# A change to a kernel

A Trainium2 kernel in raw Bass. Each change is traced through the code before it is run; then its result is given, and at the end why.

## The inputs

The reference program's inputs, by name, type and shape:

~~~text
L0_attn_a_X: float32 [8, 256, 128]
L0_attn_a_Wq: float32 [128, 256]
L0_attn_a_Wk: float32 [128, 256]
L0_attn_a_Wv: float32 [128, 256]
L0_attn_a_Wo: float32 [256, 128]
L0_attn_a_lambda_q1: float32 [16, 8]
L0_attn_a_lambda_k1: float32 [16, 8]
L0_attn_a_lambda_q2: float32 [16, 8]
L0_attn_a_lambda_k2: float32 [16, 8]
L0_attn_a_rms_scale: float32 [16]
L0_attn_b_Wq: float32 [128, 128]
L0_attn_b_Wk: float32 [128, 128]
L0_attn_b_Wv: float32 [128, 128]
L0_attn_b_Wo: float32 [128, 128]
L0_ffn_fc1_A: float32 [32, 128, 64]
L0_ffn_fc1_B: float32 [32, 64, 512]
L0_ffn_fc2_A: float32 [32, 512, 64]
L0_ffn_fc2_B: float32 [32, 64, 128]
L0_ffn_fc1_logits: float32 [32]
L0_ffn_fc2_logits: float32 [32]
~~~

## The kernel

This version passes the check below. Parts that the changes do not touch are left out, as marked.

~~~python
from contextlib import ExitStack
import numpy as np
import concourse.bass as bass
from concourse import mybir
F32 = mybir.dt.float32
BF16 = mybir.dt.bfloat16
I32 = mybir.dt.int32
ALU = mybir.AluOpType
ACT = mybir.ActivationFunctionType
AX = mybir.AxisListType.X
P = 128
SEQS, SEQ, D = 8, 256, 128
# ... lines 13 to 15 left out
HEADS, DH = 16, 8
DV = 2 * DH
# ... lines 18 to 27 left out
SCALE = float(1.0 / np.sqrt(DH))
# ... lines 29 to 36 left out
SROWS = TERMS * DH
# ... lines 38 to 54 left out
def hybrid_kernel(nc, X, Wq, Wk, Wv, Wo, lq1, lk1, lq2, lk2, rms_scale, bWq, bWk, bWv, bWo,
# ... lines 56 to 59 left out
    with ExitStack() as ctx:
        def sb(name, shape, dt=F32):
            return ctx.enter_context(nc.sbuf_tensor(name, shape, dt))
        def sem(name):
            return ctx.enter_context(nc.semaphore(name))
# ... lines 65 to 80 left out
        wqkv = sb("wqkv", [P, 3, 2 * D])
        wqk = sb("wqk", [P, 2, 2, P])
        wo_raw = sb("wo_raw", [P, 2, D])
        wo = sb("wo", [P, 2, D])
        rms_col = sb("rms_col", [P, 1])
        wb_raw = sb("wb_raw", [P, 4, D])
        wbT = sb("wbT", [P, 4, D])
        lam_in = sb("lam_in", [P, 4, HEADS * DH])
        lam_prod = sb("lam_prod", [P, 2, HEADS * DH])
        lam_sum = sb("lam_sum", [P, 2, HEADS])
        lam_exp = sb("lam_exp", [P, 2, HEADS])
        lam = sb("lam", [P, HEADS])
        logits = sb("logits", [P, 2, PRIMS])
        lg_negmax = sb("lg_negmax", [P, 2])
        lg_exp = sb("lg_exp", [P, 2, PRIMS])
        lg_sum = sb("lg_sum", [P, 2])
        lg_inv = sb("lg_inv", [P, 2])
        mix = sb("mix", [P, 2, PRIMS])
        mix_col = sb("mix_col", [P, 2, KR])
        w1 = sb("w1", [P, F])
        w2 = sb("w2", [P, FCH, D])
        values = sb("values", [P, TILES, HEADS, DV + 1])
        xn1 = sb("xn1", [P, 2, TPS, D])
        xnT1 = sb("xnT1", [P, 2, SEQ])
        qk_parts = sb("qk_parts_sb", [P, 2, 2, COMPS, SEQ], BF16)
        qk_rest = sb("qk_rest", [P, 2, 2, 512])
        a1T = sb("a1T", [P, KR, P])
        a2T = sb("a2T", [P, 4, F])
        stacks = sb("stacks", [P, 4, 2, HMAPS, SEQ], BF16)
        arena = sb("arena", [P, 20992])
        def carve(at, shape, dt=F32, parts=P):
            n = int(np.prod(shape))
            words = n if dt == F32 else n // 2
            ap = arena[0:parts, at:at + words]
            if dt != F32:
                ap = ap.bitcast(dt)
            names = "abcdef"[:len(shape)]
            if len(shape) > 1:
                ap = ap.rearrange(f"p ({' '.join(names)}) -> p {' '.join(names)}",
                                  **{k: s for k, s in zip(names[1:], shape[1:])})
            return ap, at + words
        a1, at = carve(0, (PRIMS * R,))
        b1, at = carve(at, (KR, F))
        a2, at = carve(at, (FCH, PRIMS, R))
        b2, at = carve(at, (KR, D))
        vaug, at = carve(0, (2, TPS, HEADS, DV + 1))
        rowmax, at = carve(at, (2, TPS, GMAPS))
        shift, at = carve(at, (2, SHIFT_ROWS, SEQ), BF16, GMAPS)
        probs, at = carve(at, (PROBS, BANKS_U, 512))
        ot_sb, at = carve(at, (2, SEQ))
        o_sb, at = carve(at, (2, TPS, MAPS, DV + 1))
        rden, at = carve(at, (TPS, MAPS))
        rden2, at = carve(at, (TPS, HEADS))
        o1, at = carve(at, (TPS, HEADS, DV))
        o2, at = carve(at, (TPS, HEADS, DV))
        o_n, at = carve(at, (TPS, HEADS, DV))
        msum, at = carve(at, (TPS * HEADS,))
        mrms, at = carve(at, (TPS * HEADS,))
        oT, at = carve(at, (TPS, 2, P))
        def part_of(u, side, part):
            return qk_parts[:, u, :, (Q_COMP, K_COMP)[side][part], :]
        def halves(ap):
            return ap.rearrange("p (h t) -> p h t", h=2)
        def stack_rows(slot, side, half, n):
            return stacks[TILE_ROWS * half:TILE_ROWS * half + n, slot, side]
        junk_columns = iter(range(16))
        def load_log_exp(act):
            nc.scalar.preload_act_table_set("natural_log_exp_and_others")
        def load_table(act, function):
            column = next(junk_columns)
            nc.scalar.activation(junk[:, column:column + 1], eps[:], function)
        def fill_ones(slot, filled):
            pair = float(np.array([0x3F803F80], np.uint32).view(np.float32)[0])
            k = stacks[:, slot, 1].rearrange("p m t -> p (m t)").bitcast(F32)
            nc.gpsimd.memset(k, pair).then_inc(filled, 1)
        x_in = [sem(f"x_in{i}") for i in range(4)]
        w_in = sem("w_in")
        tick_pool, tick_dve = sem("tick_pool"), sem("tick_dve")
        small_in, logits_in = sem("small_in"), sem("logits_in")
        rms_in = sem("rms_in")
        fc1_a_in, fc2_b_in = sem("fc1_a_in"), sem("fc2_b_in")
        fc1_b_in = [sem(f"fc1_b_in{i}") for i in range(4)]
        fc2_a_in = [sem(f"fc2_a_in{i}") for i in range(4)]
        consts = sem("consts")
        stacks_filled = sem("stacks_filled")
        eps_done = sem("eps_done")
        log_done = sem("log_done")
        stats_done = sem("stats_done")
        moments_done = sem("moments_done")
        rstd_done = sem("rstd_done")
        xn_done = sem("xn_done")
        xT_done = sem("xT_done")
        xnT_done = sem("xnT_done")
        proj_done = sem("proj_done")
        wqk_done = sem("wqk_done")
        high_done = sem("high_done")
        rest_done = sem("rest_done")
        mid_done = sem("mid_done")
        low_done = sem("low_done")
        v_done = sem("v_done")
        parts_out = [sem(f"parts_out{i}") for i in range(2)]
        stack_in = [sem(f"stack_in{i}") for i in range(4)]
        s_lg = sem("s_lg")
        s_lge = sem("s_lge")
        s_mix = sem("s_mix")
        lam_mul = sem("lam_mul")
        s_lam = sem("s_lam")
        s_lame = sem("s_lame")
        wbT_ps = sem("wbT_ps")
        wbT_done = sem("wbT_done")
        wo_done = sem("wo_done")
        fT_ps = sem("fT_ps")
        fT_done = sem("fT_done")
        fT_done_act = sem("fT_done_act")
        acc_done = sem("acc_done")
        w12_done = sem("w12_done")
        def load_stack(eng, g, slot):
            half = slot % 2
            seq = g // 2
            row = GMAPS * SEQ
            whole = parts_dram[seq, half]
            for w, (q_at, k_at) in enumerate(WINDOWS):
                for h in range(2):
                    src = bass.AP(whole.tensor, whole.offset + q_at * P * SEQ + h * HMAPS * SEQ,
                                  [[row, 2 * DH], [(k_at - q_at) * P * SEQ, 2], [1, HMAPS * SEQ]])
                    first = TILE_ROWS * h + 2 * DH * w
                    eng.dma_start(stacks[first:first + 2 * DH, slot].rearrange("p s m t -> p s (m t)"), src)\
                       .then_inc(stack_in[slot], 16)
        def carry_wait(eng, tick):
            eng.sem_inc(tick, 1)
        def token_moments(dve, tick, tile, n, stats_sem, aggr_sem, k, first=0, at=0):
            if past(k):
                dve.wait_ge(aggr_sem, first + 2 * k)
            carry_wait(dve, tick)
            for t in range(n):
                last = nc.vector.bn_stats(stats[:, at + t, :], xs[:, tile + t, :])
            last.then_inc(stats_sem, 1)
            dve.wait_ge(stats_sem, k + 1)
            carry_wait(dve, tick)
            for t in range(n):
                last = nc.vector.bn_aggr(moments_new[:, at + t, :], stats[:, at + t, :])
            last.then_inc(aggr_sem, 1)
            dve.wait_ge(aggr_sem, first + 2 * k + 1)
            nc.vector.tensor_scalar(moments[:, bass.ds(tile, n), :], moments_new[:, at:at + n, :], 1.0, None,
                                    op0=ALU.mult).then_inc(aggr_sem, 1)
        FGROUPS = 4 + KR
        X_BANK, PROJ_BANKS, ACC_BANK, FT_BANK = 0, (1, 2, 3, 7), 4, 5
        FACTORS = (((0, 1), ()), ((2,), (0,)), ((3,), (1,)), ((), (2,)), ((4, 5), (3,)), ((6, 7, 8), (4, 5, 6)),
                   ((9, 10, 11), (7, 8, 9)), ((12, 13), (10, 11)),
                   ((14, 15), (12, 13)), ((16,), (14,)), ((17,), (15,)), ((18,), (16,)), ((19,), (17,)), ((), (18, 19)))
        HEAD_SLOTS = len(FACTORS) - SEQS
        def proj_bank(b, i):
            return ps[:, PROJ_BANKS[(3 * b + i) % 4], :]
# ... lines 234 to 250 left out
                if i < 4:
                    dve.wait_ge(fT_ps, i + 1)
                    nc.vector.tensor_tensor(
                        a1T[:, 4 * i:4 * i + 4, :],
                        ps[:, FT_BANK + i % 2, :].rearrange("p (c d) -> p c d", c=4),
                        mix_col[:, 0, 4 * i:4 * i + 4].unsqueeze(2).to_broadcast([P, 4, P]),
                        op=ALU.mult).then_inc(fT_done, 1)
                elif not scaled_by_scalar(i):
                    dve.wait_ge(fT_ps, i + 1)
                    if i >= 8:
                        dve.wait_ge(acc_done, i - 3)
                    nc.vector.tensor_scalar(a2T[:, (i - 4) % 4, :], ps[:, FT_BANK + i % 2, :],
                                            mix_col[:, 1, i - 4:i - 3], None,
                                            op0=ALU.mult).then_inc(fT_done, 1)
        def factors_tensor(pe, slot):
            def factor_transposes(i):
                if i == 0:
                    pe.wait_ge(fc1_a_in, 16)
                if i >= 4 and i % 4 == 0:
                    pe.wait_ge(fc2_a_in[i // 4 - 1], 16 * FCH)
                if i >= 2:
                    scaled_wait(pe, i - 2)
                for j in range(4):
                    if i < 4:
                        c = 4 * i + j
                        src = a1[:, c * P:(c + 1) * P]
                    else:
                        src = a2[:, j, 2 * (i - 4):2 * (i - 3)].rearrange("p k r -> p (k r)")
                    last = nc.tensor.transpose(ps[:, FT_BANK + i % 2, j * P:(j + 1) * P], src, ident[:])
                last.then_inc(fT_ps, 1)
            def factor_products(i):
                if i < 4:
                    pe.wait_ge(fc1_b_in[i], 16)
                if i == 4:
                    pe.wait_ge(fc2_b_in, 16)
                    pe.wait_ge(w12_done, 1)
                scaled_wait(pe, i)
                for j in range(4):
                    if i < 4:
                        c = 4 * i + j
                        last = nc.tensor.matmul(ps[:, ACC_BANK, :], a1T[:, c, :], b1[:, c, :],
                                                start=(c == 0), stop=(c == KR - 1))
                    else:
                        c = i - 4
                        last = nc.tensor.matmul(ps[:, ACC_BANK, j * P:(j + 1) * P], a2T[:, c % 4, j * P:(j + 1) * P],
                                                b2[:, c, :], start=(c == 0 and j == 0),
                                                stop=(c == KR - 1), skip_group_check=True)
                last.then_inc(acc_done, 1)
            ahead, behind = FACTORS[slot]
            for n in range(max(len(ahead), len(behind))):
                if n < len(behind):
                    factor_products(behind[n])
                if n < len(ahead):
                    factor_transposes(ahead[n])
        def project_sync(sp):
            sp.dma_start(xs[:, 0:4, :], x_tiles[:, 0:4, :]).then_inc(x_in[0], 16)
            for i, w in enumerate((Wq, Wk, Wv)):
                sp.dma_start(wqkv[:, i, :], w).then_inc(w_in, 16)
            for i in range(1, 4):
                sp.dma_start(xs[:, 4 * i:4 * i + 4, :], x_tiles[:, 4 * i:4 * i + 4, :]).then_inc(x_in[i], 16)
            sp.dma_start(a1, fc1_A.rearrange("k d r -> d k r")).then_inc(fc1_a_in, 16)
            for i, w in enumerate((fc1_logits, fc2_logits)):
                sp.dma_start(logits[:, i, :], w.partition_broadcast(P)).then_inc(logits_in, 16)
            def load_fc1_b(quarter):
                c = KR // 4 * quarter
                sp.dma_start(b1[:, c:c + KR // 4], fc1_B.rearrange("k r f -> (k r) f")
                             .rearrange("(c p) f -> p c f", p=P)[:, c:c + KR // 4])\
                  .then_inc(fc1_b_in[quarter], 16)
            def load_fc2_a(quarter):
                c = slice(PRIMS // 4 * quarter, PRIMS // 4 * (quarter + 1))
                for j in range(FCH):
                    sp.dma_start(a2[:, j, c], fc2_A[c, j * P:(j + 1) * P].rearrange("k p r -> p k r"))\
# ... lines 323 to 337 stand in the diff
                    sp.dma_start(parts_dram[b, half, 0:COMPS].rearrange("c p t -> p c t"),
# ... lines 339 to 359 stand in the diff
            pool.wait_ge(consts, 1)
            nc.gpsimd.affine_select(out=ident[:], in_=ident[:], compare_op=ALU.not_equal, fill=1.0,
                                    base=0, pattern=[[-1, P]], channel_multiplier=1).then_inc(consts, 1)
            nc.gpsimd.memset(upto[:], 1.0)
            nc.gpsimd.memset(ones[:], 1.0)
            nc.gpsimd.memset(future[:], 0.0)
            nc.gpsimd.memset(future_bf[:], 0.0).then_inc(consts, 1)
            pool.wait_ge(consts, 3)
            nc.gpsimd.affine_select(out=upto[:], in_=upto[:], compare_op=ALU.is_ge, fill=0.0,
                                    base=0, pattern=[[1, P]], channel_multiplier=-1).then_inc(consts, 1)
            nc.gpsimd.affine_select(out=future_bf[:], in_=future_bf[:], compare_op=ALU.is_ge, fill=NEG,
                                    base=0, pattern=[[0, 2], [-1, P]], channel_multiplier=1)
            nc.gpsimd.affine_select(out=future[:], in_=future[:], compare_op=ALU.is_ge, fill=NEG,
                                    base=0, pattern=[[-1, P]], channel_multiplier=1).then_inc(consts, 1)
            nc.gpsimd.tensor_copy(ident_bf[:], ident[:]).then_inc(consts, 1)
            nc.gpsimd.memset(values[:, :, :, DV], 1.0)
            for slot in range(4):
                fill_ones(slot, stacks_filled)
            for b in range(SEQS):
                for side in range(2):
                    pool.wait_ge(mid_done, 2 * b + side + 1)
                    nc.gpsimd.tensor_tensor(part_of(b % 2, side, 2), halves(qk_rest[:, b % 2, side, :]),
                                            part_of(b % 2, side, 1), op=ALU.subtract).then_inc(low_done, 1)
# ... lines 383 to 400 stand in the diff
            columns(0)
# ... lines 402 to 407 stand in the diff
                    act.wait_ge(proj_done, 3 * b + side + 1)
                    nc.scalar.copy(part_of(b % 2, side, 0), halves(proj_bank(b, side))).then_inc(high_done, 1)
                act.wait_ge(proj_done, 3 * b + 3)
                for t in range(TPS):
                    last = nc.scalar.copy(values[:, TPS * b + t, :, 0:DV],
                                          proj_bank(b, 2)[:, t * 256:(t + 1) * 256]
                                          .rearrange("p (h d) -> p h d", h=HEADS))
                last.then_inc(v_done, 1)
                if b == 0:
                    for i in range(2):
                        act.wait_ge(s_lg, 2)
                        nc.scalar.activation(lg_exp[:, i, :], logits[:, i, :], ACT.Exp,
                                             bias=lg_negmax[:, i:i + 1],
                                             accum_out=lg_sum[:, i:i + 1]).then_inc(s_lge, 1)
                if b == 2:
                    act.wait_ge(s_lam, 2)
                    nc.scalar.activation(lam_exp[:], lam_sum[:], ACT.Exp).then_inc(s_lame, 1)
                if b == 4:
                    act.wait_ge(s_mix, 5)
                scale_factors_scalar(act, b)
            act.wait_ge(wbT_ps, 1)
            nc.scalar.copy(wbT[:].rearrange("p a b -> p (a b)"), ps[:, X_BANK, :]).then_inc(wbT_done, 1)
        def project_vector(dve):
            def first_moments(i):
                dve.wait_ge(x_in[i], 16)
                for t in range(4 * i, 4 * i + 4):
                    nc.vector.bn_stats(stats[:, t, :], xs[:, t, :]).then_inc(stats_done, 1)
                dve.wait_ge(stats_done, 4 * i + 4)
                for t in range(4 * i, 4 * i + 4):
                    nc.vector.bn_aggr(moments[:, t, :], stats[:, t, :]).then_inc(moments_done, 1)
            def rows(b):
                dve.wait_ge(rstd_done, b // 2 + 1)
                if b >= 2:
                    dve.wait_ge(xT_done, b - 1)
                for t in range(TPS):
                    tile = TPS * b + t
                    last = nc.vector.tensor_scalar(xn1[:, b % 2, t, :], xs[:, tile, :],
                                                   moments[:, tile, 0:1], rstd[:, tile:tile + 1],
                                                   op0=ALU.subtract, op1=ALU.mult)
                last.then_inc(xn_done, 1)
            def split(b):
                for side in range(2):
                    dve.wait_ge(high_done, 2 * b + side + 1)
                    if b >= 2:
                        dve.wait_ge(low_done, 2 * (b - 1))
                    nc.vector.tensor_tensor(
                        halves(qk_rest[:, b % 2, side, :]), halves(proj_bank(b, side)),
                        part_of(b % 2, side, 0), op=ALU.subtract).then_inc(rest_done, 1)
                for side in range(2):
                    dve.wait_ge(rest_done, 2 * b + side + 1)
                    nc.vector.tensor_copy(part_of(b % 2, side, 1), halves(qk_rest[:, b % 2, side, :]))\
# ... lines 459 to 468 stand in the diff
                                        negate=True).then_inc(s_lg, 1)
            def mixing_weights():
                dve.wait_ge(s_lge, 2)
                nc.vector.reciprocal(lg_inv[:], lg_sum[:]).then_inc(s_mix, 1)
                dve.wait_ge(s_mix, 1)
                for i in range(2):
                    nc.vector.tensor_scalar(mix[:, i, :], lg_exp[:, i, :], lg_inv[:, i:i + 1], None,
                                            op0=ALU.mult).then_inc(s_mix, 1)
                dve.wait_ge(s_mix, 3)
                for k in range(2):
                    half = slice(64 * k, 64 * k + 64)
                    nc.vector.tensor_copy(mix_col[half], mix[half].rearrange("p i (c k) -> p i c k", k=2)[:, :, :, k])\
                        .then_inc(s_mix, 1)
            def lambdas():
                dve.wait_ge(small_in, 16 * 9)
                for i in range(2):
                    nc.vector.tensor_tensor(lam_prod[:, i, :], lam_in[:, 2 * i, :], lam_in[:, 2 * i + 1, :],
                                            op=ALU.mult).then_inc(lam_mul, 1)
                for i in range(2):
                    dve.wait_ge(lam_mul, i + 1)
                    nc.vector.tensor_reduce(out=lam_sum[:, i, :],
                                            in_=lam_prod[:, i, :].rearrange("p (h d) -> p h d", d=DH),
                                            axis=AX, op=ALU.add).then_inc(s_lam, 1)
            def output_weights():
                dve.wait_ge(s_lame, 1)
                nc.vector.scalar_tensor_tensor(out=lam[:], in0=lam_exp[:, 0, :], scalar=LAMBDA_INIT,
                                               in1=lam_exp[:, 1, :], op0=ALU.add, op1=ALU.subtract)\
                    .then_inc(s_lam, 1)
                dve.wait_ge(rms_in, 16 * P // DV)
                nc.vector.tensor_scalar(wo[:], wo_raw[:], rms_col[:, 0:1], 1.0 - LAMBDA_INIT,
# ... lines 499 to 504 stand in the diff
                    mixing_weights()
                    dve.wait_ge(s_mix, 5)
                if b == 1:
                    lambdas()
                if b == 3:
                    output_weights()
                scale_factors_vector(dve, b)
                if b == 4:
                    dve.wait_ge(acc_done, 4)
                    nc.vector.tensor_copy(w1[:], ps[:, ACC_BANK, :]).then_inc(w12_done, 1)
        def project_tensor(pe):
            pe.wait_ge(consts, 2)
            pe.wait_ge(wqk_done, 2)
            def transposes(b):
                pe.wait_ge(xn_done, b + 1)
                for t in range(TPS):
                    last = nc.tensor.transpose(ps[:, X_BANK, t * P:(t + 1) * P], xn1[:, b % 2, t, :], ident[:])
                last.then_inc(xT_done, 1)
            def bank_free(b, i):
                n = 3 * b + i - 4
                if n >= 0:
                    if n % 3 == 2:
                        pe.wait_ge(v_done, n // 3 + 1)
                    else:
                        pe.wait_ge(rest_done, 2 * (n // 3) + n % 3 + 1)
            transposes(0)
            for b in range(SEQS):
                pe.wait_ge(xnT_done, b + 1)
                if b + 1 < SEQS:
                    transposes(b + 1)
                for side in range(2):
                    bank_free(b, side)
                    for c in range(2):
                        last = nc.tensor.matmul(proj_bank(b, side)[:, c * SEQ:(c + 1) * SEQ],
                                                wqk[:, side, c, :], xnT1[:, b % 2, :],
                                                start=True, stop=True)
                    last.then_inc(proj_done, 1)
                bank_free(b, 2)
                for t in range(TPS):
                    last = nc.tensor.matmul(proj_bank(b, 2)[:, t * 256:(t + 1) * 256],
                                            xnT1[:, b % 2, t * P:(t + 1) * P], wqkv[:, 2, :],
                                            start=True, stop=True)
                last.then_inc(proj_done, 1)
                factors_tensor(pe, b)
            pe.wait_ge(small_in, 16 * 9)
            for i in range(4):
                last = nc.tensor.transpose(ps[:, X_BANK, i * P:(i + 1) * P], wb_raw[:, i, :], ident[:])
            last.then_inc(wbT_ps, 1)
            pe.wait_ge(wbT_done, 1)
            pe.wait_ge(rest_done, 2 * SEQS)
            pe.wait_ge(v_done, SEQS)
        vaug_done = sem("vaug_done")
        cleared = sem("cleared")
        shift_in = [[sem(f"shift_in{i}{h}") for h in range(2)] for i in range(4)]
        scored = sem("scored")
        maxed = sem("maxed")
        maxT_done = sem("maxT_done")
        shift_hi = sem("shift_hi")
        shift_lo = sem("shift_lo")
        scoredT = sem("scoredT")
        exp_done = sem("exp_done")
        masked = sem("masked")
        pv_done = sem("pv_done")
        ot_copied = sem("ot_copied")
        ott_done = sem("ott_done")
        o_copied = sem("o_copied")
        rden_done = sem("rden_done")
        post = sem("post")
        sq_done = sem("sq_done")
        ms_raw = sem("ms_raw")
        ms_log = sem("ms_log")
        normed = sem("normed")
        nT_done = sem("nT_done")
        oT_done = sem("oT_done")
        oproj_done = sem("oproj_done")
        resid_done = sem("resid_done")
        st2_done = sem("st2_done")
        mom2_done = sem("mom2_done")
        root = sem("root")
        S_BANK, T_BANK, O_BANK, M_BANK = 0, 3, 5, 7
        TAIL = UPS + 1
        TAIL_OUT = L_OPT - UPS
        def turns(eng, emit, amid, head):
            for it in range(UNITS // SLOTS):
                for j in range(SLOTS):
                    emit(it, j)
                    if it == 0 and j <= HEAD_SLOTS:
                        head(j)
            for j in range(L_STAT - UPS + 1):
                amid(j)
                emit(UNITS // SLOTS, j)
        def unit(it, j, lag):
            return SLOTS * it + j - lag
        def group(it, j, lag):
            return (SLOTS // UPG) * it + (j - lag) // UPG
        def seq(it, j, lag):
            return (SLOTS // UPS) * it + (j - lag) // UPS
# ... lines 602 to 607 stand in the diff
                for h in range(2):
                    for part in range(SHIFT_ROWS):
                        row = TILE_ROWS * h + SROWS + part
# ... lines 611 to 618 stand in the diff
                    store_shift(g + 1, (k + 1) % 4)
                    sp.wait_ge(scoredT, BANKS_U * UPG * (g + 1))
                    load_stack(sp, g + 4, k)
            for g in range(GROUPS - 4, GROUPS - 1):
                store_shift(g + 1, (g + 1) % 4)
        def attend_gpsimd(pool, amid):
            def normalise(it, j):
                b = seq(it, j, L_NORM)
                if (j - L_NORM) % UPS == 0 and live(b, SEQS):
                    pool.wait_ge(root, FIRST + b + 1)
                    nc.gpsimd.tensor_tensor(
                        o_n.rearrange("p t h d -> p (t h) d"), o1.rearrange("p t h d -> p (t h) d"),
                        mrms.unsqueeze(2).to_broadcast([P, TPS * HEADS, DV]),
                        op=ALU.mult).then_inc(normed, 1)
            for started in (post, normed):
                pool.sem_inc(started, FIRST)
            def emit(it, j):
                n = unit(it, j, L_EXP)
                if live(n, UNITS):
                    r = (j - L_EXP) % PROBS
                    for s in range(BANKS_U):
                        pool.wait_ge(exp_done, BANKS_U * n + s + 1)
                        carry_wait(pool, tick_pool)
                        if s < 2:
                            diag = probs[:, r, s, :].rearrange("p (m q) -> p m q", m=2)[:, :, 0:P]
                        else:
                            diag = probs[:, r, s, :].rearrange("p (m q) -> p m q", m=UMAPS)
                        nc.gpsimd.affine_select(out=diag, in_=diag, compare_op=ALU.is_ge, fill=0.0, base=0,
                                                pattern=[[0, 2 if s < 2 else UMAPS], [1, P]],
                                                channel_multiplier=-1).then_inc(masked, 1)
                        if s == 1:
                            normalise(it, j)
                else:
                    normalise(it, j)
                b = seq(it, j, L_DEN)
                if (j - L_DEN) % UPS == 0 and live(b, SEQS):
                    v = (j - L_DEN) // UPS % 2
                    num = o_sb[:, v].rearrange("p t (h c) d -> p (t h) c d", c=2)
                    inv = rden.rearrange("p t (h c) -> p (t h) c", c=2)
                    pool.wait_ge(rden_done, b + 1)
                    if past(b):
                        pool.wait_ge(post, FIRST + 4 * b)
                        pool.wait_ge(normed, FIRST + b)
                    nc.gpsimd.tensor_tensor(rden2, rden.rearrange("p t (h c) -> p t h c", c=2)[:, :, :, 1],
                                            lam[:].unsqueeze(1).to_broadcast([P, TPS, HEADS]),
                                            op=ALU.mult).then_inc(post, 1)
                    nc.gpsimd.tensor_tensor(o1.rearrange("p t h d -> p (t h) d"), num[:, :, 0, 0:DV],
                                            inv[:, :, 0:1].to_broadcast([P, TPS * HEADS, DV]),
                                            op=ALU.mult).then_inc(post, 1)
                b = seq(it, j, L_DIFF)
                if (j - L_DIFF) % UPS == 0 and live(b, SEQS):
                    v = (j - L_DIFF) // UPS % 2
                    num = o_sb[:, v].rearrange("p t (h c) d -> p (t h) c d", c=2)
                    pool.wait_ge(post, FIRST + 4 * b + 1)
                    nc.gpsimd.tensor_tensor(
                        o2.rearrange("p t h d -> p (t h) d"), num[:, :, 1, 0:DV],
                        rden2.rearrange("p t h -> p (t h)").unsqueeze(2).to_broadcast([P, TPS * HEADS, DV]),
                        op=ALU.mult).then_inc(post, 1)
                    pool.wait_ge(post, FIRST + 4 * b + 3)
                    nc.gpsimd.tensor_tensor(o1, o1, o2, op=ALU.subtract).then_inc(post, 1)
            turns(pool, emit, amid, lambda slot: None)
        def attend_scalar(act, amid):
            def emit(it, j):
                n = unit(it, j, L_EXP)
                g = group(it, j, L_SHIFT)
                if live(n, UNITS):
                    r = (j - L_EXP) % PROBS
                    if past(n - PROBS + 1):
                        act.wait_ge(pv_done, n - PROBS + 1)
                    for s in range(BANKS_U):
                        act.wait_ge(scoredT, BANKS_U * n + s + 1)
                        bank = T_BANK + (j - L_EXP + s) % 2
# ... lines 691 to 703 left out
                if live(n, UNITS):
# ... lines 705 to 708 left out
                    nc.scalar.copy(ot_sb[:, r, :], ps[:, O_BANK + r, 0:SEQ]).then_inc(ot_copied, 1)
                n = unit(it, j, L_OT)
                if live(n, UNITS):
# ... lines 712 to 717 left out
                    nc.scalar.copy(o_sb[:, v, :, UMAPS * u:UMAPS * u + UMAPS, :],
                                   src[:, :, :, 0:DV + 1]).then_inc(o_copied, 1)
                columns(it, j)
                b = seq(it, j, L_VAUG)
                if (j - L_VAUG) % UPS == 0 and live(b, SEQS):
                    if past(b - 1):
                        act.wait_ge(pv_done, UPS * (b - 1))
                    nc.scalar.copy(vaug[:, (j - L_VAUG) // UPS % 2].rearrange("p t h d -> p t (h d)"),
# ... lines 726 to 745 left out
            def columns(it, j):
                b = seq(it, j, L_OPT)
                if (j - L_OPT) % UPS == 0 and live(b, SEQS):
                    act.wait_ge(nT_done, FIRST + b + 1)
                    nc.scalar.copy(oT.rearrange("p a b c -> p (a b c)"), ps[:, M_BANK, :])\
# ... lines 751 to 759 left out
            def head(slot):
                if slot < HEAD_SLOTS:
                    scale_factors_scalar(act, SEQS + slot)
                if slot == HEAD_SLOTS - 1:
                    act.wait_ge(acc_done, FGROUPS)
                    nc.scalar.copy(w2[:].rearrange("p a b -> p (a b)"), ps[:, ACC_BANK, :]).then_inc(w12_done, 1)
            turns(act, emit, amid, head)
        def attend_vector(dve, amid):
# ... lines 768 to 792 left out
            def emit(it, j):
# ... lines 794 to 818 left out
                if (j - L_DEN) % UPS == 0 and live(b, SEQS):
# ... lines 820 to 823 left out
                    nc.vector.reciprocal(rden, o_sb[:, v, :, :, DV]).then_inc(rden_done, 1)
# ... lines 825 to 835 left out
        def attend_tensor(pe, amid):
# ... lines 837 to 845 left out
            def scores(it, j, s, m):
# ... lines 847 to 849 left out
                q, k = (stack_rows(j // UPG % 4, side, half, SROWS) for side in range(2))
# ... lines 851 to 877 left out
            def shifted(it, j, s, m):
# ... lines 879 to 882 left out
                q, k = (stack_rows(jj // UPG % 4, side, half, XROWS) for side in range(2))
# ... lines 884 to 908 left out
            def weigh_values(it, j, t):
# ... lines 910 to 920 left out
                for m in range(UMAPS):
                    head = 2 * (jj % UPS) + m // 2
                    if t == 0:
                        nc.tensor.matmul(ps[32 * m:32 * m + DV + 1, O_BANK + r, 0:SEQ], vaug[:, v, 0, head, :],
                                         probs[:, p, m // 2, m % 2 * SEQ:m % 2 * SEQ + SEQ],
                                         start=True, stop=False, skip_group_check=True)
                    else:
                        last = nc.tensor.matmul(ps[32 * m:32 * m + DV + 1, O_BANK + r, P:SEQ],
# ... lines 929 to 1036 left out
        def feed_columns_scalar(act, S, k):
# ... lines 1038 to 1040 left out
            nc.scalar.copy(f_xnT[:, k % 2, :], ps[:, k % 2, :]).then_inc(S["xnT"], 1)
# ... lines 1042 to 1079 left out
        def feed_store_sync(sp):
            for k in range(TILES // BT):
                sp.wait_ge(F2["res"], k + 1)
                sp.dma_start(out_tiles[:, BT * k:BT * k + BT, :], xs[:, BT * k:BT * k + BT, :])\
                  .then_inc(F2["stored"], 16)
            sp.wait_ge(F2["stored"], 16 * TILES // BT)
        E1 = DH + 1
        EG = 3
# ... lines 1088 to 1113 left out
        def linear_gpsimd(pool, amid):
            pool.sem_inc(L["oraw"], FIRST)
            def emit(it, u):
                b, w = 2 * it + u - BACK, (u - BACK) % 2
                if live(b, SEQS):
# ... lines 1119 to 1121 left out
                    for t in range(TPS):
                        last = nc.gpsimd.tensor_tensor(
                            o[:, w, t, :].rearrange("p (h e) -> p e h", e=DH), nd[:, w, t, 0:DH, :],
                            inv[:, w, t, :].unsqueeze(1).to_broadcast([P, DH, HEADS]), op=ALU.mult)
# ... lines 1126 to 1131 left out
                if live(b, SEQS):
                    for t in range(TPS):
# ... lines 1134 to 1137 left out
                        kh = phi[:, w, t, D:2 * D].rearrange("p (h d) -> p h d", d=DH)
                        vh = vb[:, w, t, :].rearrange("p (h e) -> p e h", e=DH)
                        nc.gpsimd.tensor_tensor(
                            kv[:, w, t, 0:DH, :].rearrange("p e (h d) -> p e h d", d=DH),
                            kh.unsqueeze(1).to_broadcast([P, DH, HEADS, DH]),
                            vh.unsqueeze(3).to_broadcast([P, DH, HEADS, DH]), op=ALU.mult)\
                            .then_inc(L["kv"], 1)
                        nc.gpsimd.tensor_copy(kv[:, w, t, DH, :], phi[:, w, t, D:2 * D])\
                            .then_inc(L["kv"], 1)
            slots(pool, emit, amid)
        def linear_scalar(act, amid):
            def emit(it, u):
# ... lines 1150 to 1158 left out
                if live(b, SEQS):
                    for t in range(TPS):
# ... lines 1161 to 1167 left out
                        nc.scalar.copy(vb[:, w, t, :], ps[:, 1 + t, 2 * D:3 * D]).then_inc(L["v"], 1)
# ... lines 1169 to 1172 left out
                if live(b, SEQS):
# ... lines 1174 to 1176 left out
                    nc.scalar.copy(xnT[:, u, :], ps[:, 0, 0:TPS * P]).then_inc(L["xnT"], 1)
                b, w = 2 * it + u - BACK, (u - BACK) % 2
                if live(b, SEQS):
# ... lines 1180 to 1182 left out
                    nc.scalar.copy(oT_l[:, w, :], ps[:, 7, 0:TPS * P]).then_inc(L["oTs"], 1)
            slots(act, emit, amid)
        def linear_vector(dve, amid):
# ... lines 1186 to 1197 left out
            def sum_width(it, u, t):
                b, w = 2 * it + u - SUM, (u - SUM) % 2
                if live(b, SEQS):
# ... lines 1201 to 1203 left out
                    nc.vector.tensor_reduce(
                        out=nd[:, w, t].rearrange("p e h -> p (e h)"),
                        in_=prod[:, t].rearrange("p e (h d) -> p (e h) d", d=DH), axis=AX,
# ... lines 1207 to 1217 left out
            def emit(it, u):
# ... lines 1219 to 1228 left out
                if live(b, SEQS):
                    dve.wait_ge(L["nd"], TPS * (b + 1))
                    nc.vector.reciprocal(inv[:, w], nd[:, w, :, DH, :]).then_inc(L["inv"], 1)
# ... lines 1232 to 1240 left out
        def linear_tensor(pe, amid):
            pe.sem_inc(L["out"], FIRST)
            pe.sem_inc(L["oT"], FIRST)
            def running_sums(it, u, i):
                b, w = 2 * it + u - SUM, (u - SUM) % 2
                if live(b, SEQS):
# ... lines 1247 to 1251 left out
                    rows = kv[:, w, t, EG * e:EG * e + EG, :].rearrange("p e d -> p (e d)")
                    last = nc.tensor.matmul(bank, upto[:], rows, start=True, stop=(t == 0))
                    if t == 1:
                        rows = kv[:, w, 0, EG * e:EG * e + EG, :].rearrange("p e d -> p (e d)")
                        last = nc.tensor.matmul(bank, ones[:], rows, start=False, stop=True)
# ... lines 1257 to 1297 left out
        with nc.Block() as block:
            @block.sync
            def _(sp):
                project_sync(sp)
                attend_sync(sp)
                feed_store_sync(sp)
# ... lines 1304 to 1475 left out
def kernel(**inputs):
# ... lines 1477 to 1486 left out
    for i, (shape, dtype) in enumerate(_OUTS):
# ... lines 1488 to 1492 left out
~~~

## The check

Each version is built for the chip and then run in the instruction-level simulator with its race detector on. The run must end, and the outputs must be finite and agree with the reference within bounds. A version can fail by a data race, a semaphore race, a deadlock, NaN or inf, wrong values, a read of memory that it has not written, or a refusal by the build. The simulator fills memory that was never written with NaN and refuses most reads of bytes that still belong to an earlier tile. The race detector takes semaphore waits and drains, with what follows from them, as order. Queue order serves between TensorE's matmuls and transposes, except in the row-tile case below; on another engine it does not order a compute instruction's write after an earlier compute instruction's read, whatever the distance. It also counts as data races, when nothing orders them, two engines on one PSUM bank and 32-partition quadrant, reads included; two matmuls from different row tiles of one tiling mode into one bank and quadrant; and two Pool instructions in which different Q7 cores both read or both write the same 16 partitions, the cores being counted from each operand's start partition. A wait on an engine's compute instruction covers its earlier compute instructions. Most reads of SBUF or PSUM bytes last written under another tensor's name are refused, padding included.

## Change 1, to the kernel above

~~~diff
--- before.py
+++ after.py
@@ -323,15 +323,7 @@
                       .then_inc(fc2_a_in[quarter], 16)
             load_fc1_b(0)
             load_fc1_b(1)
-            for i, w in enumerate((bWq, bWk, bWv, bWo)):
-                sp.dma_start(wb_raw[:, i, :], w).then_inc(small_in, 16)
-            sp.dma_start(wo_raw[:, :, :], Wo.rearrange("(c p) n -> p c n", p=P)).then_inc(small_in, 16)
-            for i, w in enumerate((lq1, lk1, lq2, lk2)):
-                sp.dma_start(lam_in[:, i, :],
-                             w.rearrange("h d -> (h d)").partition_broadcast(P)).then_inc(small_in, 16)
-            for i in range(P // DV):
-                sp.dma_start(rms_col[DV * i:DV * (i + 1), :],
-                             rms_scale.rearrange("(p a) -> p a", a=1)).then_inc(rms_in, 16)
+            load_fc1_b(2)
             for b in range(SEQS):
                 sp.wait_ge(low_done, 2 * b + 2)
                 for half in range(2):
@@ -339,21 +331,29 @@
                                  qk_parts[:, b % 2, half]).then_inc(parts_out[b % 2], 16)
                 sp.dma_start(parts_dram[b, :, K0_AGAIN].rearrange("h p t -> p h t"),
                              part_of(b % 2, 1, 0)).then_inc(parts_out[b % 2], 16)
-                if b < 2:
-                    load_fc1_b(2 + b)
-                if b == 2:
+                if b == 0:
+                    load_fc1_b(3)
+                    for i, w in enumerate((lq1, lk1, lq2, lk2)):
+                        sp.dma_start(lam_in[:, i, :],
+                                     w.rearrange("h d -> (h d)").partition_broadcast(P)).then_inc(small_in, 16)
+                if b == 1:
                     sp.dma_start(b2, fc2_B.rearrange("k r f -> (k r) f").rearrange("(c p) f -> p c f", p=P))\
                       .then_inc(fc2_b_in, 16)
-                if b == 6:
+                if b == 5:
                     sp.wait_ge(parts_out[0], 48)
                     sp.wait_ge(stacks_filled, 4)
                     load_stack(sp, 0, 0)
-                if 3 <= b < 7:
-                    load_fc2_a(b - 3)
-                if b == 6:
+                if 2 <= b < 6:
+                    load_fc2_a(b - 2)
+                if b == 2:
+                    for i in range(P // DV):
+                        sp.dma_start(rms_col[DV * i:DV * (i + 1), :],
+                                     rms_scale.rearrange("(p a) -> p a", a=1)).then_inc(rms_in, 16)
+                if b == 5:
                     load_stack(sp, 1, 1)
-            for u in range(2):
-                sp.wait_ge(parts_out[u], 48 * SEQS // 2)
+                    for i, w in enumerate((bWq, bWk, bWv, bWo)):
+                        sp.dma_start(wb_raw[:, i, :], w).then_inc(small_in, 16)
+                    sp.dma_start(wo_raw[:, :, :], Wo.rearrange("(c p) n -> p c n", p=P)).then_inc(small_in, 16)
         def project_gpsimd(pool):
             nc.gpsimd.memset(eps[:], LN_EPS).then_inc(eps_done, 1)
             nc.gpsimd.memset(ident[:], 0.0).then_inc(consts, 1)
@@ -383,18 +383,18 @@
         def project_scalar(act):
             act.wait_ge(eps_done, 1)
             load_log_exp(act)
-            for i in range(4):
-                if i == 1:
-                    act.wait_ge(w_in, 16 * 3)
-                    for side in range(2):
-                        nc.scalar.copy(wqk[:, side].rearrange("k c (d m) -> k c d m", d=DH),
-                                       wqkv[:, side].rearrange("k (c m d) -> k c d m", c=2, d=DH))\
-                            .then_inc(wqk_done, 1)
+            def first_roots(i):
                 c = slice(4 * i, 4 * i + 4)
                 act.wait_ge(moments_done, 4 * i + 4)
                 nc.scalar.activation(log_var[:, c], moments[:, c, 1], ACT.Ln, bias=eps[:, 0:1]).then_inc(log_done, 1)
                 act.wait_ge(log_done, i + 1)
                 nc.scalar.activation(rstd[:, c], log_var[:, c], ACT.Exp, scale=-0.5).then_inc(rstd_done, 1)
+            first_roots(0)
+            act.wait_ge(w_in, 16 * 3)
+            for side in range(2):
+                nc.scalar.copy(wqk[:, side].rearrange("k c (d m) -> k c d m", d=DH),
+                               wqkv[:, side].rearrange("k (c m d) -> k c d m", c=2, d=DH))\
+                    .then_inc(wqk_done, 1)
             def columns(b):
                 act.wait_ge(xT_done, b + 1)
                 nc.scalar.copy(xnT1[:, b % 2, :], ps[:, X_BANK, 0:SEQ]).then_inc(xnT_done, 1)
@@ -402,6 +402,8 @@
             for b in range(SEQS):
                 if b + 1 < SEQS:
                     columns(b + 1)
+                if b < 3:
+                    first_roots(b + 1)
                 if b >= 2:
                     act.wait_ge(parts_out[b % 2], 48 * (b // 2))
                 for side in range(2):
@@ -459,10 +461,8 @@
                         .then_inc(mid_done, 1)
             first_moments(0)
             rows(0)
+            rows(1)
             first_moments(1)
-            rows(1)
-            first_moments(2)
-            first_moments(3)
             dve.wait_ge(logits_in, 16 * 2)
             for i in range(2):
                 nc.vector.tensor_reduce(out=lg_negmax[:, i:i + 1], in_=logits[:, i, :], axis=AX, op=ALU.max,
@@ -499,6 +499,8 @@
                                         op0=ALU.mult, op1=ALU.mult).then_inc(wo_done, 1)
             for b in range(SEQS):
                 split(b)
+                if b < 2:
+                    first_moments(b + 2)
                 if b + 2 < SEQS:
                     rows(b + 2)
                 if b == 0:
@@ -602,6 +604,7 @@
         def shifts_before(it, j):
             return (SLOTS // UPG) * it + (j - L_SHIFT - 1) // UPG + 1
         def attend_sync(sp):
+            sp.wait_ge(parts_out[1], 48)
             load_stack(sp, 2, 2)
             def store_shift(g, slot):
                 sp.wait_ge(shift_lo, g + 1)
@@ -611,8 +614,10 @@
                         sp.dma_start(stacks[row:row + 1, slot, 0],
                                      shift[HMAPS * h:HMAPS * (h + 1), slot % 2, part, :])\
                           .then_inc(shift_in[slot][h], 16)
+            load_stack(sp, 3, 3)
             store_shift(0, 0)
-            load_stack(sp, 3, 3)
+            for u in range(2):
+                sp.wait_ge(parts_out[u], 48 * SEQS // 2)
             for it in range(GROUPS // 4 - 1):
                 for k in range(4):
                     g = 4 * it + k
~~~

### Trace

1. Hunks, in the diff's order.
 - `project_sync` start: the four `wb_raw` loads, `wo_raw`, four `lam_in` loads (`small_in`) and eight `rms_col` loads (`rms_in`) leave the preamble. `load_fc1_b(2)` enters (`b1`, `fc1_b_in[2]`).
 - `project_sync` loop: `load_fc1_b(3)` and the `lam_in` loads at b == 0; `b2` at b == 1; `fc2_A` quarters at b = 2..5; `rms_col` at b == 2; stacks 0 and 1 at b == 5; `wb_raw` and `wo_raw` at b == 5. The closing `parts_out` waits leave.
 - `project_scalar`: the four Ln/Exp rounds become `first_roots(i)`, round 0 before `wqk`, rounds 1..3 inside trips b = 0..2 (`log_var`, `rstd`, `log_done`, `rstd_done`).
 - `project_vector`: `rows(1)` before `first_moments(1)`; `first_moments(2)` and `(3)` in trips 0 and 1 (`stats`, `moments`).
 - `attend_sync`: a wait on `parts_out[1]` at 48, `load_stack(sp, 3, 3)` before `store_shift(0, 0)`, then the two 192 waits.

2. `fc1_b_in` has one semaphore per quarter, and `factor_products(i)` waits `fc1_b_in[i]` at 16. Product 2 comes at slot 3 (`FACTORS[3]` is `((), (2,))`) and product 3 at slot 4. Quarter 3 is issued after `low_done` reaches 2, which needs only sequence 0. No cycle there.

3. Do the moved moments feed their readers in time? The scalar queue runs `first_roots(0)` (`moments_done` 4), the `wqk` copies, then `columns(0)`. The vector queue runs `first_moments(0)`, `rows(0)` and `rows(1)`, both on `rstd_done` 1, then `first_moments(1)`.
 TensorE gets `xn_done` 1, transposes, gets `xnT_done` 1, then `transposes(1)` on `xn_done` 2, so `columns(1)` completes.
 `first_roots(1)` needs `moments_done` 8, given by `first_moments(1)` with no wait on the scalar side beyond `x_in[1]`. At vector trip 0, `first_moments(2)` needs `x_in[2]`, and `rows(2)` needs `rstd_done` 2, supplied by `first_roots(1)` in scalar trip 0 before that trip's high copies. At trip 2, `rows(4)` needs `rstd_done` 3, from `first_roots(2)` in scalar trip 1. `rows(6)` at trip 4 needs 4, from scalar trip 2. These close.

4. Logits at trip 0: the vector queue waits `logits_in` 32 before the loop, from loads that remain in the preamble. `s_lg` reaches 2, the scalar queue at b == 0 gives `s_lge` 2, `mixing_weights` reaches `s_mix` 5. `rows(2)` precedes it and is satisfied as in step 3. The vector queue therefore reaches trip 1.

5. Count the moved semaphore `small_in`. Increments: four `lam_in` loads at b == 0 give 64. Four `wb_raw` loads and one `wo_raw` load at b == 5 give 80. The total is 144 = 16 * 9, and it is reached only after sync trip 5.
 Readers: `lambdas()` opens with `dve.wait_ge(small_in, 16 * 9)`, and TensorE waits the same value after its loop. The diff changes neither. The vector loop still has `if b == 1:` followed by `lambdas()`.
 Question: can the vector queue get 144 at its trip 1?

6. Follow the sync queue. Trip b opens with `sp.wait_ge(low_done, 2 * b + 2)`. Trip 5 needs `low_done` 12. The Pool loop gives `low_done` 2b + side + 1 after `pool.wait_ge(mid_done, 2 * b + side + 1)`, so 12 needs `mid_done` 12. `mid_done` comes only from `split(b)` on the vector queue, two per call, so 12 needs `split(5)`.
 The vector queue stands inside trip 1: it has done `split(0)` and `split(1)`, so `mid_done` is 4 and `low_done` at most 4. Sync passes trips 0 (2) and 1 (4) and stops at trip 2, which needs 6. `small_in` then stands at 64.

7. Does another increment of `small_in` exist? The old preamble held exactly nine loads of 16, matching the constant in passing code, and the replaced block accounts for all nine. No other `small_in` increment is printed, and the Trainium skill has a DMA copy raise its semaphore to 16 once all its data has landed, so four loads give 64 and not more. The vector queue waits for 144, sync waits for `low_done` 6, Pool waits for `mid_done` 5, and `mid_done` 5 waits for the vector queue. The cycle is closed.

8. The other engines do not break it. Scalar trip 2 can write high parts after `parts_out[0]` reaches 48, giving `high_done` 6, but `split(2)` lies behind `lambdas()` on the vector queue. At b == 2 scalar also waits `s_lam` 2, which `lambdas()` produces. TensorE stops on a PSUM bank held for `rest_done` from a later split.

9. Remaining places. `rms_in` gets eight increments of 16 = 128 = `16 * P // DV`, issued at sync trip 2 and needed by `output_weights` at vector trip 3; `low_done` 6 needs only `split(2)`, so this placement would be sound by itself.
 The `b2` load at sync trip 1 and the `fc2_A` quarters at trips 2..5 precede TensorE slots 4 and later without a visible cycle.

10. `parts_out[0]` at 48 for stack 0: scalar waits 48 before overwriting the sequence 0 parts, so sequence 2 stores cannot fill that count early. The same holds for `parts_out[1]` and sequence 1, through `48 * (b // 2)` at b = 3. Stacks 2 and 3 read sequence 1 only, covered by the new wait. Groups from 4 on come after both 192 waits. No race shows here.

11. Weighing: the only fault found is the cycle of steps 5 to 8. It holds on every schedule, since queue order alone puts `lambdas()` before `split(2)`. No race or unwritten read was found on the path before it. The forecast is that all engines stop during the projection phase around vector trip 1, a deadlock.

Verdict before the run: it deadlocks (chance of passing: 2 in 100).

### Result

The version deadlocked.

~~~text
DeadlockException: Deadlock detected!
simulate(): machine quiescent with 52 timeline(s) still parked — deadlock:
  core 0 I-1245: parked on SemWait { wait: SyncWait { sync_type: semaphore, id: 147, ant_name: Some("s_lam"), wait_mode: sem_ge_imm, wait_value: Some(2), wait_reg: None }, receive_overhead_ns: 8 }
  core 0 I-2695: parked on SemWait { wait: SyncWait { sync_type: semaphore, id: 107, ant_name: Some("small_in"), wait_mode: sem_ge_imm, wait_value: Some(144), wait_reg: None }, receive_overhead_ns: 7 }
  core 0 I-369: parked on SemWait { wait: SyncWait { sync_type: semaphore, id: 134, ant_name: Some("mid_done"), wait_mode: sem_ge_imm, wait_value: Some(5), wait_reg: None }, receive_overhead_ns: 35 }
[cut]
~~~

## Trying a fix

Steps 5 to 7 found this cycle: I-2695 is the `small_in` wait for 144 in `lambdas()` and I-369 the Pool wait for `mid_done` 5; I-1245, the scalar wait for `s_lam` 2, only hangs behind `lambdas()` (step 8). `lambdas()` needs only its four loads, 64. That wait also covered `wo_raw` for `output_weights()`, whose load must therefore precede the multiply there, at vector trip 3.

~~~diff
--- before.py
+++ after.py
@@ -347,4 +347,5 @@
                     load_fc2_a(b - 2)
                 if b == 2:
+                    sp.dma_start(wo_raw[:, :, :], Wo.rearrange("(c p) n -> p c n", p=P)).then_inc(small_in, 16)
                     for i in range(P // DV):
                         sp.dma_start(rms_col[DV * i:DV * (i + 1), :],
@@ -354,5 +355,4 @@
                     for i, w in enumerate((bWq, bWk, bWv, bWo)):
                         sp.dma_start(wb_raw[:, i, :], w).then_inc(small_in, 16)
-                    sp.dma_start(wo_raw[:, :, :], Wo.rearrange("(c p) n -> p c n", p=P)).then_inc(small_in, 16)
         def project_gpsimd(pool):
             nc.gpsimd.memset(eps[:], LN_EPS).then_inc(eps_done, 1)
@@ -481,5 +481,5 @@
                         .then_inc(s_mix, 1)
             def lambdas():
-                dve.wait_ge(small_in, 16 * 9)
+                dve.wait_ge(small_in, 16 * 4)
                 for i in range(2):
                     nc.vector.tensor_tensor(lam_prod[:, i, :], lam_in[:, 2 * i, :], lam_in[:, 2 * i + 1, :],
@@ -495,4 +495,5 @@
                                                in1=lam_exp[:, 1, :], op0=ALU.add, op1=ALU.subtract)\
                     .then_inc(s_lam, 1)
+                dve.wait_ge(small_in, 16 * 5)
                 dve.wait_ge(rms_in, 16 * P // DV)
                 nc.vector.tensor_scalar(wo[:], wo_raw[:], rms_col[:, 0:1], 1.0 - LAMBDA_INIT,
~~~

`small_in` now reaches 64 at sync trip 0, 80 at trip 2 and 144 at trip 5. The increments after 64 and 80 wait for `low_done` 6 and 12, so for `split(2)` and `split(5)`, which follow the two vector waits; the counts are not ambiguous. TensorE keeps 144. The remaining risk is a fault that the deadlock hid in the attention phase, such as a left-out reader of the moved loads or of the stacks. Chance of passing: 87 in 100.

The patched version passed the check.

The run confirms that the cycle is gone and that `small_in` at 64, 80 and 144 lets every engine finish without a race; the patched version was not run on a chip. The patch cures the fault. It gives up the late `wo_raw` load, now at sync trip 2 instead of 5. Calling `output_weights()` at vector trip 6 or 7, behind 144, looks possible from the printed lines, though the readers of `wo` are not printed; neither that nor any single hunk was tested alone.

## Why change 1 failed

The rule follows from queue order: a threshold must be reachable from increments that do not depend on what the waiter does only after that wait. Work that the waiter did before the wait may stand behind them, as `split(2)` does behind the load that brings `small_in` to 80 in the patch. Before the change all nine loads stood ahead of sync's first `low_done` wait, so 144 needed nothing from the vector queue. A chip would hang too (not run), as the Trainium skill lists unsatisfiable semaphore waits as a cause of hangs.

The trace in hindsight. The forecast was right, and steps 5 to 7 decided it. Step 8 is false in "TensorE stops on a PSUM bank held for `rest_done`". Bank waits through b == 2 need at most `rest_done` 4, which `split(1)` supplies. At b == 3 `transposes(4)` comes before any bank wait and needs `xn_done` 5, from `rows(4)` in vector trip 2, so that is the latest place TensorE can stop; `scaled_wait` is left out. The slip does not touch the cycle. The trace did not ask what else the 144 wait covered: `output_weights()` has no wait of its own for `wo_raw`. The findings of steps 3, 9 and 10 stay consistent with the patched version's pass.

To carry over. When loads that share one counting semaphore are moved to different trips of an issuing loop, check for every waiter that its full threshold can be reached before the issuing queue first waits on something that waiter produces only after its own wait.
